# A change to a kernel

A Trainium2 kernel in raw Bass. Each change is traced through the code before it is run; then its result is given, and at the end why.

## The inputs

From the reference program:

~~~python
kernel_name = 'mk_adj_ffn_d2_adj_r2_13e86f'
~~~

The reference program's inputs, by name, type and shape:

~~~text
x: float32 [128, 128, 128]
adj: int32 [128, 128]
L0_gnn_W: float32 [128, 128]
L0_gnn_a: float32 [256, 1]
L0_ffn_gamma: float32 [128]
L0_ffn_beta: float32 [128]
L0_ffn_Wr: float32 [128, 8]
L0_ffn_br: float32 [8]
L0_ffn_W1: float32 [8, 128, 256]
L0_ffn_b1: float32 [8, 256]
L0_ffn_W2: float32 [8, 256, 128]
L0_ffn_b2: float32 [8, 128]
L1_gnn_W: float32 [128, 128]
L1_gnn_a: float32 [256, 1]
L1_ffn_router_w: float32 [32, 128]
L1_ffn_router_b: float32 [32]
L1_ffn_W1: float32 [32, 128, 32]
L1_ffn_b1: float32 [32, 32]
L1_ffn_W2: float32 [32, 32, 128]
L1_ffn_b2: float32 [32, 128]
~~~

## The kernel

This version passes the check below. Parts that the changes do not touch are left out, as marked.

~~~python
from contextlib import ExitStack
import concourse.bass as bass
from concourse import mybir
F32 = mybir.dt.float32
F32R = mybir.dt.float32r
BF16 = mybir.dt.bfloat16
I32 = mybir.dt.int32
U32 = mybir.dt.uint32
ALU = mybir.AluOpType
ACT = mybir.ActivationFunctionType
AX = mybir.AxisListType
P = 128
NGRAPH = 128
G = 4
T = G * P
NGROUP = NGRAPH // G
E0, H0 = 8, 256
C0 = H0 // P
E1, H1 = 32, 32
NCH = E1 * H1 // P
SLOTS = 8
assert E0 == SLOTS and NCH == SLOTS
EPS = 1e-5
SLOPE = (0.2, 0.01)
MASKED = -1e30
LAG = dict(A=0, a=1, B=2, C=3, D=4, E=5, e=6, F=7, M=8, O=9)
NITER = NGROUP + LAG["O"]
NTURN = NGROUP + LAG["F"] - LAG["C"]
FIRST = 12
class At:
    def __init__(self, j, p, lag, total=NGROUP):
        self.j, self.p, self.lag, self.total = j, p, lag, total
        self.n = 2 * j + (p - lag)
        self.fixed = isinstance(j, int)
    @property
    def par(self):
        return (self.p - self.lag) % 2
    @property
    def half(self):
        return self.j + (self.p - self.lag) // 2
    def live(self):
        return not self.fixed or 0 <= self.n < self.total
    def before(self, k):
        return At(self.j, self.p, self.lag + k, self.total)
    def count(self, per, k):
        if not self.fixed:
            return per * self.n + k
        if self.n < 0:
            return None
        return per * self.total if self.n >= self.total else per * self.n + k
def stages(j, p):
    at = {k: At(j, p, lag) for k, lag in LAG.items()}
    at["W"] = At(j, p, LAG["C"], NTURN)
    return at
def program(nc, x, adj, W_0, a_0, gamma, beta, Wr, br, W1_0, b1_0, W2_0, b2_0,
            W_1, a_1, rw, rb, W1_1, b1_1, W2_1, b2_1, out):
    ctx = ExitStack()
    with ctx:
        def sb(name, shape, dt=F32):
            return ctx.enter_context(nc.sbuf_tensor(name, shape, dt))
        def pb(name):
            return ctx.enter_context(nc.psum_tensor(name, [P, T], F32))
        sems = {}
        def sem(name):
            if name not in sems:
                sems[name] = ctx.enter_context(nc.semaphore(name))
            return sems[name]
        def after(eng, name, g, per=1, k=1):
            v = g.count(per, k)
            if v is not None:
                eng.wait_ge(sem(name), v)
        def settle():
            nc.vector.memset(spare[:, :], 0.0)
        WCOL = 3 * E1
        NWB = 4
        ident = sb("ident", [P, P])
        identb = sb("identb", [P, P], BF16)
        mask = [sb(f"mask{l}", [P, P], BF16) for l in range(2)]
        Wg = [sb(f"Wg{l}", [P, P + 1]) for l in range(2)]
        wa = sb("wa", [P, 2, 2])
        ones = sb("ones", [P, P])
        wa2rep = [sb(f"wa2rep{l}", [P, P]) for l in range(2)]
        gcol = sb("gcol", [P, 1])
        bcol = sb("bcol", [P, 1])
        b1col = sb("b1col", [P, E0 * C0])
        b1row = sb("b1row", [E0 * C0, P])
        wr_sb = sb("wr_sb", [P, E0])
        brow = sb("brow", [P, E0])
        rw_row = sb("rw_row", [E1, P])
        rwT = sb("rwT", [P, E1])
        rbrow = sb("rbrow", [P, E1])
        iota_i = sb("iota_i", [P, E1], I32)
        iota = sb("iota", [P, E1])
        spare = sb("spare", [P, 1])
        eps = sb("eps", [P, G])
        neghalf = sb("neghalf", [P, G])
        w1hi = sb("w1hi", [P, E0 * H0], F32R)
        w1lo = sb("w1lo", [P, E0 * H0], F32R)
        w2hi = sb("w2hi", [P, E0 * C0, P], F32R)
        w2lo = sb("w2lo", [P, E0 * C0, P], F32R)
        b2col = sb("b2col", [P, E0])
        b2row = sb("b2row", [E0, P])
        v1hi = sb("v1hi", [P, E1 * H1], F32R)
        v1lo = sb("v1lo", [P, E1 * H1], F32R)
        v2hi = sb("v2hi", [P, NCH, P], F32R)
        v2lo = sb("v2lo", [P, NCH, P], F32R)
        c2 = sb("c2", [64, P], F32R)
        sel = sb("sel", [WCOL, E1 * H1], F32R)
        x0 = [sb(f"x0_{p}", [P, G, P]) for p in range(2)]
        x0k = [sb(f"x0k_{p}", [P, G, P]) for p in range(2)]
        x1 = [sb(f"x1_{p}", [P, G, P]) for p in range(2)]
        x2 = [sb(f"x2_{p}", [P, G, P]) for p in range(2)]
        prT = {k: sb(f"prT{k}", [P, T]) for k in "BF"}
        st = {k: sb(f"st{k}", [P, G, 6]) for k in "ACEF"}
        mv = {k: sb(f"mv{k}", [P, G, 2]) for k in "ACEF"}
        ve = {k: sb(f"ve{k}", [P, G]) for k in "ACEF"}
        rs = {k: sb(f"rs{k}", [P, G]) for k in "ACEF"}
        v2t = sb("v2t", [P, 4, G])
        xn = {k: sb(f"xn{k}", [P, G, P]) for k in "AE"}
        xn["C"], xn["F"] = xn["A"], xn["E"]
        xnT = {k: sb(f"xnT{k}", [P, T]) for k in "ACEF"}
        hg = {k: [sb(f"hg{k}{p}", [P, G, P]) for p in range(2)] for k in "AE"}
        s1 = {k: sb(f"s1{k}", [P, G]) for k in "AE"}
        tt = {k: sb(f"tt{k}", [P, G, P]) for k in "AE"}
        em = {k: sb(f"em{k}", [P, G]) for k in "AE"}
        sc = {k: sb(f"sc{k}", [P, G, P]) for k in "AE"}
        pr = {k: sb(f"pr{k}", [P, G, P]) for k in "BF"}
        rsum = {k: sb(f"rsum{k}", [P, G]) for k in "BF"}
        rinv = {k: sb(f"rinv{k}", [P, G]) for k in "BF"}
        z = {k: sb(f"z{k}", [P, G, P]) for k in "BF"}
        zneg = sb("zneg", [P, G, P])
        xhi = {k: [sb(f"xhi{k}{p}", [P, T], F32R) for p in range(2)] for k in "CF"}
        xlo = {k: [sb(f"xlo{k}{p}", [P, T], F32R) for p in range(2)] for k in "CF"}
        lg = {"C": sb("lgC", [P, G, E0]), "F": sb("lgF", [P, G, E1])}
        top = {k: sb(f"top{k}", [P, G, 8]) for k in "CF"}
        idx = {k: sb(f"idx{k}", [P, G, 8], U32) for k in "CF"}
        idf = {k: sb(f"idf{k}", [P, G, 2]) for k in "CF"}
        dif = sb("dif", [P, G])
        th = sb("th", [P, G])
        w01 = sb("w01", [P, 2, G])
        oh2 = sb("oh2", [P, 2, G, E0])
        ohw = sb("ohw", [P, 2, G, E0])
        wb = [sb(f"wb{s}", [P, T]) for s in range(NWB)]
        x1n = sb("x1n", [P, G, P])
        wo = sb("wo", [P, G, P])
        woT = [sb(f"woT{p}", [WCOL, T], F32R) for p in range(2)]
        wT = sb("wT", [P, T])
        with ExitStack() as early:
            def raw(name, shape, dt=F32):
                return early.enter_context(nc.sbuf_tensor(name, shape, dt))
            v1raw = raw("v1raw", [P, E1 * H1])
            v2raw = raw("v2raw", [P, NCH, P])
            selraw = raw("selraw", [WCOL, E1 * H1])
            selhi = raw("selhi", [WCOL, E1 * H1], F32R)
            c2raw = raw("c2raw", [64, P])
            c2hi = raw("c2hi", [64, P], F32R)
            w1raw = raw("w1raw", [P, E0 * H0])
# ... lines 158 to 169 left out
        hhi = [[sb(f"hhi{s}{c}", [P, T], F32R) for c in range(C0)] for s in range(2)]
        hlo = [[sb(f"hlo{s}{c}", [P, T], F32R) for c in range(C0)] for s in range(2)]
        ym = [sb(f"ym{s}", [P, T]) for s in range(2)]
        acc = [sb(f"acc{p}", [P, T]) for p in range(2)]
        ZB = [pb("Z0"), pb("Z1")]
        YB = pb("Y")
        OB = pb("O")
        TP0 = pb("TP0")
        TP1 = pb("TP1")
        HB = pb("H")
        SB = pb("S")
        TPB = dict(A=TP0, B=TP0, C=TP0, E=TP1, F=TP1)
        def g4(t):
            return t[:, :].rearrange("p (g f) -> p g f", g=G)
        def each(body):
            def run(eng, before={}):
                for i in range(FIRST):
                    if i in before:
                        before[i]()
                    body(i // 2, i % 2)
                with eng.Fori(FIRST // 2, NGROUP // 2) as j:
                    for p in range(2):
                        body(j, p)
                for i in range(NGROUP, NITER):
                    body(i // 2, i % 2)
            return run
        def h3(k):
            return (HB if k == "A" else TP1)[:, 0:(G - 1) * (P + 1)].rearrange("p (g f) -> p g f", g=G - 1)
        def h4(k):
            n = "AE".index(k) * (P + 1)
            return TP0[:, n:n + P + 1]
        def half_bank(s, c):
            return ZB[(s + c) % 2]
        def chunk_bank(s):
            return ZB[s % 2]
        def l2_done(eng, g, s):
            if s >= 2:
                after(eng, "d_l2", g, E0, s - 1)
            else:
                after(eng, "d_l2", g.before(1), E0, E0 + s - 1)
        def m2_done(eng, g, s):
            if s >= 2:
                after(eng, "m_l2", g, NCH, s - 1)
            else:
                after(eng, "m_l2", g.before(1), NCH, NCH + s - 1)
        NGRAPHIN, NMIXIN, NMIX2IN = 5, 10, 4
        wrows = nc.dram_tensor("wrows", [2, E0, T], F32, kind="Internal").ap()
        xg = x.rearrange("(n g) t f -> n t g f", g=G)
        og = out.rearrange("(n g) t f -> n t g f", g=G)
        block = ctx.enter_context(nc.Block())
        @block.sync
        def _(sp):
            def graph_const(dst, src):
                sp.dma_start(dst, src).then_inc(sem("graph_in"), 16)
            def mix_const(dst, src):
                sp.dma_start(dst, src).then_inc(sem("mix_in"), 16)
            def mix2_const(dst, src):
                sp.dma_start(dst, src).then_inc(sem("mix2_in"), 16)
            graph_const(adj_i[:, :], adj)
            graph_const(Wg[0][:, 0:P], W_0)
            graph_const(Wg[1][:, 0:P], W_1)
            for l, a in enumerate((a_0, a_1)):
                graph_const(arow[:, l, :, :], a.rearrange("(o k f) u -> o k (f u)", o=1, k=2).broadcast_to([P, 2, P]))
            def load_first():
                mix_const(b1row[:, :], b1_0.rearrange("e (c p) -> (e c) p", c=C0))
                mix_const(b2row[:, :], b2_0)
                mix_const(rw_row[:, :], rw)
                mix_const(gcol[:, :], gamma.rearrange("(p u) -> p u", u=1))
                mix_const(bcol[:, :], beta.rearrange("(p u) -> p u", u=1))
                mix_const(wr_sb[:, :], Wr)
                mix_const(brow[:, :], br.rearrange("(u e) -> u e", u=1).broadcast_to([P, E0]))
                mix_const(rbrow[:, :], rb.rearrange("(u e) -> u e", u=1).broadcast_to([P, E1]))
                mix_const(w1raw[:, :].rearrange("p (e h) -> p e h", e=E0), W1_0.rearrange("e d h -> d e h"))
                mix_const(w2raw[:, :, :], W2_0.rearrange("e (c p) d -> p (e c) d", c=C0))
            def load_second():
                mix2_const(v1raw[:, :].rearrange("p (e h) -> p e h", e=E1), W1_1.rearrange("e d h -> d e h"))
                mix2_const(v2raw[:, :, :], W2_1.rearrange("(c q) h d -> (q h) c d", c=NCH))
                for r in range(2):
                    mix2_const(c2raw[32 * r:32 * r + 32, :], b2_1)
                for r in range(2):
                    sp.dma_start(selraw[32 * r:32 * r + 32, :].rearrange("e (f h) -> e f h", f=E1),
                                 b1_1.rearrange("e (u h) -> e u h", u=1).broadcast_to([E1, E1, H1])).then_inc(sem("b1_in"), 16)
            def load(g):
                if g.before(2).live():
                    sp.wait_ge(sem(f"kept{g.par}"), 16 * g.half)
                sp.dma_start(x0[g.par][:, :, :], xg[g.n]).then_inc(sem(f"x0_in{g.par}"), 16)
            def spread(g, e):
                if e == 0:
                    after(sp, "w_out", g, 16, 16)
                elif e >= NWB:
                    after(sp, "ym", g, E0, e - NWB + 1)
                elif e >= 2:
                    after(sp, "ym", g.before(1), E0, E0 + e - NWB + 1)
                sp.dma_start(wb[e % NWB][:, :], wrows[g.par, e:e + 1, :].broadcast_to([P, T])).then_inc(sem(f"wb_in{e % NWB}"), 16)
            @each
            def body(j, p):
                g = At(j, p, LAG["A"])
                if g.live():
                    load(g)
                D = At(j, p, LAG["D"])
                if D.live():
                    after(sp, "woT", At(j, p, LAG["D"], NTURN))
                    sp.dma_start(wrows[D.par, :, :], wT[WCOL:WCOL + E0, :]).then_inc(sem("w_out"), 16)
                    for e in range(NWB):
                        spread(D, e)
                g = At(j, p, LAG["a"])
                if g.live():
                    if g.before(2).live():
                        after(sp, "x1", g.before(2))
                    else:
                        after(sp, "xnA", g)
                    sp.dma_start(x0k[g.par][:, :, :], x0[g.par][:, :, :]).then_inc(sem(f"kept{g.par}"), 16)
                if D.live():
                    spread(D, NWB)
                g = At(j, p, LAG["O"])
                if g.live():
                    after(sp, "fin", g)
                    sp.dma_start(og[g.n], fin[g.par][:, :, :]).then_inc(sem(f"stored{g.par}"), 16)
                if D.live():
                    for e in range(NWB + 1, E0):
                        spread(D, e)
            body(sp, {3: load_first, 5: load_second})
            for p in range(2):
                sp.wait_ge(sem(f"stored{p}"), 16 * (NGROUP // 2))
        @block.gpsimd
        def _(pool):
            pool.memset(neghalf[:, :], -0.5)
            pool.memset(eps[:, :], EPS)
            pool.memset(ident[:, :], 0.0).then_inc(sem("zeroed"), 1)
            pool.wait_ge(sem("zeroed"), 1)
            pool.affine_select(out=ident[:, :], in_=ident[:, :], compare_op=ALU.not_equal, fill=1.0, base=0,
                               pattern=[[-1, P]], channel_multiplier=1).then_inc(sem("ident"), 1)
            pool.iota(iota_i[:, :], pattern=[[1, E1]], base=0, channel_multiplier=0).then_inc(sem("iota"), 1)
            def bias_rows():
                pool.wait_ge(sem("b1_in"), 32)
                pool.wait_ge(sem("masked"), 1)
                pool.wait_ge(sem("iota"), 1)
                for r in range(3):
                    if r:
                        pool.wait_ge(sem("sel_raw"), r)
                    part = selraw[32 * r:32 * r + 32, :].rearrange("e (f h) -> e f h", f=E1)
                    pool.affine_select(out=part, in_=part, compare_op=ALU.is_equal, fill=0.0, base=0,
                                       pattern=[[-1, E1], [0, H1]], channel_multiplier=1).then_inc(sem("sel_raw"), 1)
                pool.wait_ge(sem("sel_raw"), 3)
            def first_lo():
                pool.wait_ge(sem("w_hi"), 2)
                pool.tensor_tensor(w2lo[:, :, :], w2raw[:, :, :], w2hi[:, :, :].bitcast(F32),
                                   ALU.subtract).then_inc(sem("w2_lo"), 1)
            def second_lo():
                pool.wait_ge(sem("v_hi"), 1)
                pool.tensor_tensor(v1lo[:, :], v1raw[:, :], v1hi[:, :].bitcast(F32), ALU.subtract)
                pool.tensor_tensor(v2lo[:, :, :], v2raw[:, :, :], v2hi[:, :, :].bitcast(F32),
                                   ALU.subtract).then_inc(sem("v_lo"), 1)
            def rstd(k, g):
                after(pool, f"moments{k}", g)
                pool.tensor_tensor(ve[k][:, :], mv[k][:, :, 1], eps[:, :], ALU.add).then_inc(sem(f"var_eps{k}"), 1)
                after(pool, f"var_eps{k}", g)
                if k != "C":
                    after(pool, f"xn{k}", g.before(1))
                    pool.tensor_tensor(rs[k][:, :], ve[k][:, :], neghalf[:, :], ALU.pow).then_inc(sem(f"rstd{k}"), 1)
                    return
                c = [v2t[:, n, :] for n in range(4)]
                pool.tensor_tensor(c[0], ve[k][:, :], neghalf[:, :], ALU.pow).then_inc(sem("second"), 1)
                after(pool, "second", g, 5, 1)
                pool.tensor_tensor(c[1], c[0], c[0], ALU.mult).then_inc(sem("second"), 1)
                after(pool, "second", g, 5, 2)
                pool.tensor_tensor(c[2], c[1], mv[k][:, :, 1], ALU.mult).then_inc(sem("second"), 1)
                after(pool, "second", g, 5, 3)
                pool.tensor_tensor(c[1], c[2], eps[:, :], ALU.add).then_inc(sem("second"), 1)
                after(pool, "second", g, 5, 4)
                pool.tensor_tensor(c[3], c[1], neghalf[:, :], ALU.pow).then_inc(sem("second"), 1)
                after(pool, "second", g, 5, 5)
                after(pool, f"xn{k}", g.before(1))
                pool.tensor_tensor(rs[k][:, :], c[0], c[3], ALU.mult).then_inc(sem(f"rstd{k}"), 1)
            def round_rest(k, g):
                after(pool, f"xhi{k}", g)
                user, n = ("d_l1", E0 * C0) if k == "C" else ("m_l1", NCH)
                after(pool, user, g.before(2), n, n)
                pool.tensor_tensor(xlo[k][g.par][:, :], xnT[k][:, :], xhi[k][g.par][:, :].bitcast(F32),
                                   ALU.subtract).then_inc(sem(f"xlo{k}"), 1)
            @each
            def body(j, p):
                at = stages(j, p)
                for s in range(SLOTS):
                    g = at["D"]
                    if g.live():
                        after(pool, "hhi1", g, E0, s + 1)
                        l2_done(pool, g, s)
                        pool.tensor_tensor(hlo[s % 2][1][:, :], hid[s % 2][1][:, :], hhi[s % 2][1][:, :].bitcast(F32),
                                           ALU.subtract).then_inc(sem("hlo1"), 1)
                    for k, slot in (("C", 2), ("F", 4), ("E", 5)):
                        if s == slot and at[k].live():
                            rstd(k, at[k])
                    if s == 6 and at["F"].live():
                        round_rest("F", at["F"])
                    g, e = (at["D"].before(1), SLOTS - 1) if s == 0 else (at["D"], s - 1)
                    if g.live() and e >= 1:
                        after(pool, "ym", g, SLOTS, e + 1)
                        if e >= 2:
                            after(pool, "ysum", g, SLOTS - 1, e - 1)
                        to = acc[g.par]
                        pool.tensor_tensor(to[:, :], to[:, :], ym[e % 2][:, :], ALU.add).then_inc(sem("ysum"), 1)
                    if s == 0 and at["A"].live():
                        rstd("A", at["A"])
                    if s == 5 and at["a"].live():
                        g = at["a"]
                        after(pool, "rowmaxA", g)
                        pool.tensor_tensor(sc["A"][:, :, :], sc["A"][:, :, :], em["A"][:, :].unsqueeze(2).broadcast_to([P, G, P]),
                                           ALU.subtract).then_inc(sem("scoreA"), 1)
                    if s == 6 and at["C"].live():
                        round_rest("C", at["C"])
                    g = at["C"]
                    if s == 3 and g.live():
                        after(pool, "x1", g)
                        after(pool, "x2", g.before(2))
                        pool.tensor_tensor(x1[g.par][:, :, :], x1n[:, :, :], ones[:, :].unsqueeze(1).broadcast_to([P, G, P]),
                                           ALU.mult).then_inc(sem("x1c"), 1)
            body(pool, {4: first_lo, 6: bias_rows, 7: second_lo})
        @block.scalar
        def _(act):
            def xT_out(k, g):
                after(act, f"xn_ps{k}", g)
                if k in "AE":
                    after(act, f"s_ps{k}", g.before(1))
                else:
                    after(act, f"lg_ps{k}", g.before(1))
                    after(act, f"xlo{k}", g.before(1))
                if k == "C":
                    act.activation(xnT[k][:, :], TPB[k][:, :], ACT.Identity, scale=gcol[:, 0:1],
                                   bias=bcol[:, 0:1]).then_inc(sem(f"xnT{k}"), 1)
                else:
                    act.activation(xnT[k][:, :], TPB[k][:, :], ACT.Copy).then_inc(sem(f"xnT{k}"), 1)
            def round_rows(k, g):
                after(act, f"xnT{k}", g)
                user, n = ("d_l1", E0 * C0) if k == "C" else ("m_l1", NCH)
                after(act, user, g.before(2), n, n)
                act.activation(xhi[k][g.par][:, :], xnT[k][:, :], ACT.Copy).then_inc(sem(f"xhi{k}"), 1)
            def h_out(k, g):
                after(act, f"h_ps{k}", g)
                after(act, f"att_ps{'B' if k == 'A' else 'F'}", g.before(2))
                act.activation(hg[k][g.par][:, 0:G - 1, :], h3(k)[:, :, 0:P], ACT.Copy)
                act.activation(hg[k][g.par][:, G - 1, :], h4(k)[:, 0:P], ACT.Copy).then_inc(sem(f"h{k}"), 1)
            def prT_out(k, g):
                after(act, f"pr_ps{k}", g)
                after(act, f"att_ps{k}", g.before(1))
                act.activation(prT[k][:, :], TP1[:, :], ACT.Copy).then_inc(sem(f"prT{k}"), 1)
            def exps(at):
                for k, src in (("F", "E"), ("B", "A")):
                    g = at[k]
                    if g.live():
                        after(act, f"score{src}", g)
                        after(act, f"pr_ps{k}", g.before(1))
                        after(act, f"rsum{k}", g.before(1))
                        act.activation(pr[k][:, :, :], sc[src][:, :, :], ACT.Exp).then_inc(sem(f"pr{k}"), 1)
                g = at["C"]
                if g.live():
                    after(act, "zneg", g)
                    act.activation(zneg[:, :, :], zneg[:, :, :], ACT.Exp).then_inc(sem("eneg"), 1)
            @each
            def body(j, p):
                at = stages(j, p)
                for s in range(SLOTS):
                    g = at["D"]
                    if g.live():
                        for c in range(C0):
                            n = C0 * s + c
                            after(act, "d_l1", g, E0 * C0, n + 1)
                            if s >= 2:
                                after(act, f"hlo{c}", g, E0, s - 1)
                            else:
                                after(act, f"hlo{c}", g.before(1), E0, E0 + s - 1)
                            act.activation(hid[s % 2][c][:, :], half_bank(s, c)[:, :], ACT.Gelu,
# ... lines 442 to 451 left out
                    g = at["M"].before(1)
                    if s == 0 and g.live():
                        after(act, "m_l2", g, NCH, NCH)
                        after(act, "out_ps", g.before(1))
# ... lines 456 to 458 left out
                    if s == 1:
                        for k in "ae":
                            after(act, f"s1{k.upper()}", at[k])
                        for k in "ae":
                            if at[k].live():
                                h_out(k.upper(), at[k])
                    if s == 2 and at["A"].live():
                        xT_out("A", at["A"])
                    if s == 2 and at["F"].live():
                        prT_out("F", at["F"])
                    if s == 4:
# ... lines 470 to 473 left out
                    if s == 5:
                        if at["C"].live():
                            round_rows("C", at["C"])
                        if at["F"].live():
                            xT_out("F", at["F"])
                    if s == 6 and at["F"].live():
                        round_rows("F", at["F"])
                    if s == 6 and at["C"].live():
                        after(act, "dif", at["C"])
                        act.activation(th[:, :], dif[:, :], ACT.Tanh, scale=0.5).then_inc(sem("tanh"), 1)
# ... lines 484 to 495 left out
            def round_weights():
                act.wait_ge(sem("mix_in"), 16 * NMIXIN)
                act.activation(w1hi[:, :], w1raw[:, :], ACT.Copy).then_inc(sem("w_hi"), 1)
                act.activation(w2hi[:, :, :], w2raw[:, :, :], ACT.Copy).then_inc(sem("w_hi"), 1)
            def round_second():
                act.wait_ge(sem("mix2_in"), 16 * NMIX2IN)
                act.activation(v1hi[:, :], v1raw[:, :], ACT.Copy)
                act.activation(v2hi[:, :, :], v2raw[:, :, :], ACT.Copy).then_inc(sem("v_hi"), 1)
            def columns():
                act.wait_ge(sem("cols"), 1)
            body(act, {3: round_weights, 4: columns, 6: round_second})
        @block.vector
        def _(dve):
            steps = [0]
            def link(ins):
                steps[0] += 1
                ins.then_inc(sem("setup_v"), 1)
                dve.wait_ge(sem("setup_v"), steps[0])
# ... lines 514 to 521 left out
            for l in range(2):
                dve.tensor_scalar(mask[l][:, :], adj_m[:, l, :], -MASKED, None, ALU.mult)
            link(dve.reduce_sum(wa[:, :, :], wprod[:, :, :, :], AX.X))
            for l in range(2):
                dve.tensor_copy(Wg[l][:, P:P + 1], wa[:, l, 0:1])
                dve.tensor_scalar(wa2rep[l][:, :], ones[:, :], wa[:, l, 1:2], None, ALU.mult)
            dve.wait_ge(sem("ident"), 1)
            dve.tensor_copy(identb[:, :], ident[:, :]).then_inc(sem("graph_consts"), 1)
            def mask_rows():
                dve.memset(selraw[64:WCOL, :], MASKED).then_inc(sem("masked"), 1)
                dve.wait_ge(sem("iota"), 1)
                dve.tensor_copy(iota[:, :], iota_i[:, :])
            def columns():
                dve.wait_ge(sem("cols_ps"), 1)
                dve.tensor_copy(rwT[:, :], YB[:, 0:E1])
                dve.tensor_copy(b2col[:, :], YB[:, E1 + E0 * C0:E1 + E0 * C0 + E0])
                dve.tensor_copy(b1col[:, :], YB[:, E1:E1 + E0 * C0]).then_inc(sem("cols"), 1)
            def first_weights():
                dve.wait_ge(sem("w_hi"), 1)
                dve.tensor_tensor(w1lo[:, :], w1raw[:, :], w1hi[:, :].bitcast(F32), ALU.subtract).then_inc(sem("w1_lo"), 1)
                columns()
            def biases():
                dve.wait_ge(sem("sel_raw"), 3)
                dve.wait_ge(sem("mix2_in"), 16 * NMIX2IN)
                dve.tensor_copy(c2hi[:, :], c2raw[:, :])
                link(dve.tensor_copy(selhi[:, :], selraw[:, :]))
                dve.tensor_copy(c2[0:32, :], c2hi[0:32, :].bitcast(F32))
                dve.tensor_tensor(c2[32:64, :], c2raw[32:64, :], c2hi[32:64, :].bitcast(F32), ALU.subtract)
                dve.tensor_copy(sel[0:32, :], selhi[0:32, :].bitcast(F32))
                dve.tensor_tensor(sel[32:64, :], selraw[32:64, :], selhi[32:64, :].bitcast(F32), ALU.subtract)
                dve.tensor_copy(sel[64:WCOL, :], selhi[64:WCOL, :].bitcast(F32)).then_inc(sem("biases"), 1)
            def biases_and_weights():
                biases()
                dve.wait_ge(sem("v_lo"), 1)
            def stats(k, g, xin):
                for n in range(G):
                    last = dve.bn_stats(st[k][:, n, :], xin[:, n, :])
                last.then_inc(sem(f"stats{k}"), 1)
                after(dve, f"stats{k}", g)
                after(dve, f"rstd{k}", g.before(1))
                settle()
                for n in range(G):
                    last = dve.bn_aggr(mv[k][:, n, :], st[k][:, n, :])
                last.then_inc(sem(f"moments{k}"), 1)
            def norm(k, g, xin):
                after(dve, f"rstd{k}", g)
                after(dve, f"xn_ps{k}", g.before(1))
                for n in range(G):
                    last = dve.tensor_scalar(xn[k][:, n, :], xin[:, n, :], mv[k][:, n, 0:1], rs[k][:, n:n + 1],
                                             ALU.subtract, ALU.mult)
                last.then_inc(sem(f"xn{k}"), 1)
            def s1_out(k, g):
                after(dve, f"h_ps{k}", g)
                after(dve, f"raw{k}", g.before(1))
                dve.tensor_copy(s1[k][:, 0:G - 1], h3(k)[:, :, P])
                dve.tensor_copy(s1[k][:, G - 1:G], h4(k)[:, P:P + 1]).then_inc(sem(f"s1{k}"), 1)
            def raw_scores(k, g):
                after(dve, f"s1{k}", g)
                after(dve, f"s_ps{k}", g)
                after(dve, f"leaky{k}", g.before(1))
                dve.tensor_tensor(tt[k][:, :, :], g4(SB), s1[k][:, :].unsqueeze(2).broadcast_to([P, G, P]),
                                  ALU.add).then_inc(sem(f"raw{k}"), 1)
            def scores(k, g):
                l = "AE".index(k)
                after(dve, f"raw{k}", g)
                after(dve, f"pr{'B' if k == 'A' else 'F'}", g.before(1))
                dve.scalar_tensor_tensor(sc[k][:, :, :], tt[k][:, :, :], SLOPE[l], tt[k][:, :, :], ALU.mult,
                                         ALU.max).then_inc(sem(f"leaky{k}"), 1)
# ... lines 590 to 596 left out
            def row_sums(k, g):
                after(dve, f"pr{k}", g)
                dve.reduce_sum(rsum[k][:, :], pr[k][:, :, :], AX.X).then_inc(sem(f"rsum{k}"), 1)
                after(dve, f"rsum{k}", g)
                after(dve, f"z{k}", g.before(1))
                dve.reciprocal(rinv[k][:, :], rsum[k][:, :]).then_inc(sem(f"rinv{k}"), 1)
            def attended(k, g):
                after(dve, f"rinv{k}", g)
                after(dve, f"att_ps{k}", g)
                if k == "B":
                    after(dve, "x1a", g.before(1))
                dve.tensor_tensor(z[k][:, :, :], g4(HB), rinv[k][:, :].unsqueeze(2).broadcast_to([P, G, P]),
                                  ALU.mult).then_inc(sem(f"z{k}"), 1)
                after(dve, f"z{k}", g)
            def logits(k, g, bias, n):
                after(dve, f"lg_ps{k}", g)
                dve.tensor_tensor(lg[k][:, :, :], SB[:, 0:G * n].rearrange("p (g e) -> p g e", g=G),
                                  bias[:, :].unsqueeze(1).broadcast_to([P, G, n]), ALU.add).then_inc(sem(f"lg{k}"), 1)
                after(dve, f"lg{k}", g)
                settle()
# ... lines 617 to 627 left out
            def body(j, p):
                at = stages(j, p)
                A, B, C, D, E, F, M, O, W = (at[k] for k in "ABCDEFMOW")
                for s in range(SLOTS):
                    if s == 5 and F.live():
                        after(dve, "xn_psE", E.before(1))
                        norm("F", F, x3[F.par])
                    if s == 5 and at["a"].live():
                        scores("A", at["a"])
                    if s == 7 and E.live():
                        after(dve, "xn_psF", F)
                        norm("E", E, x2[E.par])
                    if s == 1:
                        after(dve, "h_psE", at["e"])
                        for k in "ae":
                            if at[k].live():
                                s1_out(k.upper(), at[k])
                        if at["a"].live():
                            raw_scores("A", at["a"])
                    if D.live():
                        after(dve, "hhi0", D, E0, s + 1)
                        l2_done(dve, D, s)
                        dve.tensor_tensor(hlo[s % 2][0][:, :], hid[s % 2][0][:, :], hhi[s % 2][0][:, :].bitcast(F32),
                                          ALU.subtract).then_inc(sem("hlo0"), 1)
                    if M.live():
                        after(dve, "relu", M, NCH, s + 1)
                        m2_done(dve, M, s)
                        dve.scalar_tensor_tensor(rlo[s % 2][:, :], chunk_bank(s)[:, :], 0.0,
                                                 rhi[s % 2][:, :].bitcast(F32), ALU.max,
                                                 ALU.subtract).then_inc(sem("rlo"), 1)
                    g, e = (D.before(1), SLOTS - 1) if s == 0 else (D, s - 1)
                    if g.live():
                        after(dve, "d_l2", g, E0, e + 1)
                        after(dve, f"wb_in{e % NWB}", g, 32, 16 * (e // NWB + 1))
                        if e == 0:
                            after(dve, "y_ps", g.before(2))
                            to = acc[g.par]
                        else:
                            to = ym[e % 2]
                            if e >= 3:
                                after(dve, "ysum", g, SLOTS - 1, e - 2)
                            else:
                                after(dve, "ysum", g.before(1), SLOTS - 1, SLOTS - 1 + min(e - 2, 0))
                        dve.scalar_tensor_tensor(to[:, :], YB[:, :], b2col[:, e:e + 1], wb[e % NWB][:, :], ALU.add,
                                                 ALU.mult).then_inc(sem("ym"), 1)
                    if s == 0 and A.live():
                        dve.wait_ge(sem(f"x0_in{A.par}"), 16 * (A.half + 1))
                        stats("A", A, x0[A.par])
                        after(dve, "xn_psC", C.before(1))
                        norm("A", A, x0[A.par])
                    if s == 1:
                        if at["e"].live():
                            raw_scores("E", at["e"])
                        if C.live():
                            after(dve, "x1c", C.before(1))
                            dve.wait_ge(sem(f"kept{C.par}"), 16 * (C.half + 1))
                            dve.scalar_tensor_tensor(x1n[:, :, :], z["B"][:, :, :], 0.0, x0k[C.par][:, :, :], ALU.max,
                                                     ALU.add).then_inc(sem("x1a"), 1)
                            after(dve, "x1a", C)
                            after(dve, "eneg", C)
                            dve.scalar_tensor_tensor(x1n[:, :, :], zneg[:, :, :], 1.0, x1n[:, :, :],
                                                     ALU.subtract, ALU.add).then_inc(sem("x1"), 1)
                            after(dve, "x1", C)
                            stats("C", C, x1n)
                    if s == 2:
                        if F.live():
                            row_sums("F", F)
                        if B.live():
                            row_sums("B", B)
                        if O.live():
                            after(dve, "out_ps", O)
                            if O.before(2).live():
                                dve.wait_ge(sem(f"stored{O.par}"), 16 * O.half)
                            dve.tensor_tensor(fin[O.par][:, :, :], g4(TP0), x3[O.par][:, :, :], ALU.add).then_inc(sem("fin"), 1)
                    if s == 3:
                        if F.live():
                            attended("F", F)
                            after(dve, "fin", F.before(2))
                            dve.scalar_tensor_tensor(x3[F.par][:, :, :], z["F"][:, :, :], 0.0, x2[F.par][:, :, :], ALU.max,
                                                     ALU.add).then_inc(sem("x3"), 1)
                        if C.live():
                            after(dve, "xn_psA", A)
                            norm("C", C, x1n)
                        if E.live():
                            after(dve, "y_ps", E)
                            after(dve, "x3", E.before(2))
                            dve.tensor_tensor(x2[E.par][:, :, :], g4(TP0), x1[E.par][:, :, :], ALU.add).then_inc(sem("x2"), 1)
                        if F.live():
                            after(dve, "x3", F)
                            stats("F", F, x3[F.par])
                    if s == 4:
                        if E.live():
                            after(dve, "x2", E)
                            stats("E", E, x2[E.par])
                    if s == 5:
                        if C.live():
                            logits("C", C, brow, E0)
                            after(dve, "tanh", C.before(1))
                            dve.tensor_tensor(dif[:, :], top["C"][:, :, 0], top["C"][:, :, 1], ALU.subtract).then_inc(sem("dif"), 1)
                            after(dve, "idfC", C)
                            for n in range(2):
                                dve.tensor_tensor(oh2[:, n, :, :], iota[:, 0:E0].unsqueeze(1).broadcast_to([P, G, E0]),
                                                  idf["C"][:, :, n:n + 1].broadcast_to([P, G, E0]),
                                                  ALU.is_equal).then_inc(sem("oh2"), 1)
                    if s == 6:
                        if F.live():
# ... lines 734 to 736 left out
                            for r in range(3):
                                op = ALU.not_equal if r == 2 else ALU.is_equal
                                last = dve.tensor_tensor(wo[:, :, r * E1:(r + 1) * E1],
                                                         iota[:, :].unsqueeze(1).broadcast_to([P, G, E1]),
                                                         idf["F"][:, :, 0:1].broadcast_to([P, G, E1]), op)
                            last.then_inc(sem("ohc"), 1)
                        if C.live():
                            after(dve, "tanh", C)
                            dve.tensor_scalar(w01[:, 0, :], th[:, :], 0.5, 0.5, ALU.mult, ALU.add)
                            dve.tensor_scalar(w01[:, 1, :], th[:, :], -0.5, 0.5, ALU.mult, ALU.add).then_inc(sem("w01"), 1)
                            after(dve, "w01", C)
                            after(dve, "oh2", C, 2, 2)
# ... lines 749 to 753 left out
                            dve.tensor_tensor(wo[:, :, WCOL:WCOL + E0], ohw[:, 0, :, :], ohw[:, 1, :, :],
                                              ALU.add).then_inc(sem("wcat"), 1)
                    if s == 7:
                        if B.live():
                            attended("B", B)
                            after(dve, "x1", B.before(1))
                            dve.tensor_scalar(zneg[:, :, :], z["B"][:, :, :], 0.0, None, ALU.min).then_inc(sem("zneg"), 1)
                        if at["e"].live():
                            scores("E", at["e"])
            body(dve, {1: mask_rows, 4: first_weights, 7: biases_and_weights})
        @block.tensor
        def _(pe):
            pe.wait_ge(sem("ident"), 1)
            pe.wait_ge(sem("graph_consts"), 1)
            def columns():
                pe.wait_ge(sem("mix_in"), 16 * NMIXIN)
                pe.transpose(YB[:, 0:E1], rw_row[:, :], ident[0:E1, 0:E1])
                pe.transpose(YB[:, E1:E1 + E0 * C0], b1row[:, :], ident[0:E0 * C0, 0:E0 * C0])
                pe.transpose(YB[:, E1 + E0 * C0:E1 + E0 * C0 + E0], b2row[:, :],
                             ident[0:E0, 0:E0]).then_inc(sem("cols_ps"), 1)
            def weights():
                columns()
                pe.wait_ge(sem("cols"), 1)
                pe.wait_ge(sem("w1_lo"), 1)
                pe.wait_ge(sem("w2_lo"), 1)
            def second_weights():
                pe.wait_ge(sem("biases"), 1)
                pe.wait_ge(sem("v_lo"), 1)
            def turn(bank, src, done, n=P):
                for q in range(G):
                    last = pe.transpose(bank[0:n, q * P:(q + 1) * P], src[:, q, :], ident[:, :])
                last.then_inc(sem(done), 1)
            def rows(k, g):
                after(pe, f"xn{k}", g)
                turn(TPB[k], xn[k], f"xn_ps{k}")
            def front_h(k, g):
                l = "AE".index(k)
                after(pe, f"xnT{k}", g)
                for q in range(G):
                    to = h3(k)[:, q, :] if q < G - 1 else h4(k)
                    last = pe.matmul(to, xnT[k][:, q * P:(q + 1) * P], Wg[l][:, :], start=(q in (0, G - 1)),
                                     stop=(q >= G - 2), skip_group_check=True)
                last.then_inc(sem(f"h_ps{k}"), 1)
            def front_s(k, g):
                l = "AE".index(k)
                pe.matmul(SB[:, :], wa2rep[l][:, :], xnT[k][:, :], start=True, stop=False)
                pe.matmul(g4(SB), identb[:, :], mask[l][:, :].unsqueeze(1).broadcast_to([P, G, P]), start=False,
                          stop=True).then_inc(sem(f"s_ps{k}"), 1)
            def attend(k, src, g):
                after(pe, f"prT{k}", g)
                for q in range(G):
                    last = pe.matmul(HB[:, q * P:(q + 1) * P], prT[k][:, q * P:(q + 1) * P], hg[src][g.par][:, q, 0:P],
                                     start=(q == 0), stop=(q == G - 1), skip_group_check=True)
                last.then_inc(sem(f"att_ps{k}"), 1)
            def route(k, g, w, n):
                after(pe, f"xnT{k}", g)
                for q in range(G):
                    last = pe.matmul(SB[:, q * n:(q + 1) * n], xnT[k][:, q * P:(q + 1) * P], w[:, :],
                                     start=(q == 0), stop=(q == G - 1), skip_group_check=True)
                last.then_inc(sem(f"lg_ps{k}"), 1)
            @each
            def body(j, p):
                at = stages(j, p)
                A, B, C, D, E, F, M, O, W = (at[k] for k in "ABCDEFMOW")
                def split(out_, w_hi, w_lo, k, g, stop, done):
                    hi, lo = xhi[k][g.par], xlo[k][g.par]
                    pe.matmul(out_[:, :], w_hi, hi[:, :], start=True, stop=False)
                    pe.matmul(out_[:, :], w_lo, hi[:, :], start=False, stop=False)
                    last = pe.matmul(out_[:, :], w_hi, lo[:, :], start=False, stop=stop)
                    if stop:
                        last.then_inc(sem(done), 1)
                def first_layer(s, c):
                    n = C0 * s + c
                    if c == 0:
                        after(pe, "gelu", D, E0 * C0, C0 * s)
                    else:
                        after(pe, "rlo", M, NCH, s)
                    w = slice(n * P, (n + 1) * P)
                    split(half_bank(s, c), w1hi[:, w], w1lo[:, w], "C", D, True, "d_l1")
                def second_layer(g, e):
                    if e == 0:
                        after(pe, "ym", g.before(1), E0, E0)
                    else:
                        after(pe, "ym", g, E0, e)
                    for c in range(C0):
# ... lines 839 to 853 left out
                def free(bank, n):
                    for m, (name, g) in enumerate(users[bank]):
                        after(pe, name, g if m < n else g.before(1))
                def second_chunk(g, c):
                    if c == 0:
                        after(pe, "oT", g.before(1))
                    after(pe, "rlo", g, NCH, c + 1)
                    pe.matmul(OB[:, :], v2hi[:, c, :], rhi[c % 2][:, :], start=(c == 0), stop=False)
                    pe.matmul(OB[:, :], v2lo[:, c, :], rhi[c % 2][:, :], start=False, stop=False)
                    last = pe.matmul(OB[:, :], v2hi[:, c, :], rlo[c % 2][:, :], start=False, stop=False)
                    if c == NCH - 1:
                        last = pe.matmul(OB[:, :], c2[:, :], woT[g.par][0:2 * E1, :], start=False, stop=True)
                    last.then_inc(sem("m_l2"), 1)
                for s in range(SLOTS):
                    if D.live():
# ... lines 869 to 871 left out
                        first_layer(s, 1)
                    chunk = (M.before(1), NCH - 1) if s == 0 else (M, s - 1)
                    if chunk[0].live() and D.live():
                        second_chunk(*chunk)
                    if s == 1:
# ... lines 877 to 890 left out
                    if M.live():
# ... lines 892 to 894 left out
                        if D.live():
                            after(pe, "gelu", D, E0 * C0, C0 * s + 1)
                        else:
                            after(pe, "gelu", D.before(1), E0 * C0, E0 * C0)
                        after(pe, "rlo", M, NCH, max(s - 1, 0))
                        w = slice(s * P, (s + 1) * P)
                        zb = chunk_bank(s)
                        split(zb, v1hi[:, w], v1lo[:, w], "F", M, False, None)
                        pe.matmul(zb[:, :], sel[:, w], woT[M.par][0:WCOL, :], start=False, stop=True).then_inc(sem("m_l1"), 1)
                    if chunk[0].live() and not D.live():
                        second_chunk(*chunk)
                    g, e = (D.before(1), SLOTS - 1) if s == 0 else (D, s - 1)
                    if g.live():
                        second_layer(g, e)
                    if s == 1 and at["e"].live():
                        free("S", 1)
                        front_s("E", at["e"])
                    if s == 1 and A.live():
                        free("TP0", 2)
                        rows("A", A)
                    if s == 2:
                        if F.live():
# ... lines 917 to 935 left out
                    if s == 4:
                        if C.live():
                            free("TP0", 5)
                            rows("C", C)
                        if B.live():
                            free("TP1", 2)
                            after(pe, "prB", B)
                            turn(TP1, pr["B"], "pr_psB")
                    if s == 5:
                        if F.live():
                            free("TP1", 3)
                            rows("F", F)
                        if C.live():
                            free("S", 2)
# ... lines 950 to 957 left out
                    if s == 7:
                        if E.live():
                            free("TP1", 4)
                            rows("E", E)
                        if W.live():
                            free("TP0", 6)
# ... lines 964 to 967 left out
_INS = ["x", "adj", "L0_gnn_W", "L0_gnn_a", "L0_ffn_gamma", "L0_ffn_beta", "L0_ffn_Wr", "L0_ffn_br", "L0_ffn_W1",
        "L0_ffn_b1", "L0_ffn_W2", "L0_ffn_b2", "L1_gnn_W", "L1_gnn_a", "L1_ffn_router_w", "L1_ffn_router_b",
        "L1_ffn_W1", "L1_ffn_b1", "L1_ffn_W2", "L1_ffn_b2"]
def kernel(**inputs):
# ... lines 972 to 976 left out
    for name in _INS:
        a = np.ascontiguousarray(inputs[name])
        arrays[f"in_{name}"] = a
        args.append(nc.dram_tensor(f"in_{name}", a.shape, mybir.dt.from_np(a.dtype), kind="ExternalInput").ap())
    o = nc.dram_tensor("out", [NGRAPH, P, P], F32, kind="ExternalOutput").ap()
# ... lines 982 to 985 left out
~~~

## The check

Each version is built for the chip and then run in the instruction-level simulator with its race detector on. The run must end, and the outputs must be finite and agree with the reference within bounds. A version can fail by a data race, a semaphore race, a deadlock, NaN or inf, wrong values, a read of memory that it has not written, or a refusal by the build. The simulator fills memory that was never written with NaN and refuses most reads of bytes that still belong to an earlier tile. The race detector takes semaphore waits and drains, with what follows from them, as order. Queue order serves between TensorE's matmuls and transposes, except in the row-tile case below; on another engine it does not order a compute instruction's write after an earlier compute instruction's read, whatever the distance. It also counts as data races, when nothing orders them, two engines on one PSUM bank and 32-partition quadrant, reads included; two matmuls from different row tiles of one tiling mode into one bank and quadrant; and two Pool instructions in which different Q7 cores both read or both write the same 16 partitions, the cores being counted from each operand's start partition. A wait on an engine's compute instruction covers its earlier compute instructions. Most reads of SBUF or PSUM bytes last written under another tensor's name are refused, padding included.

## Change 1, to the kernel above

~~~diff
--- before.py
+++ after.py
@@ -107,6 +107,7 @@
         c2 = sb("c2", [64, P], F32R)
         sel = sb("sel", [WCOL, E1 * H1], F32R)
         x0 = [sb(f"x0_{p}", [P, G, P]) for p in range(2)]
+        row = [sb(f"row_{p}", [P, G], U32) for p in range(2)]
         x0k = [sb(f"x0k_{p}", [P, G, P]) for p in range(2)]
         x1 = [sb(f"x1_{p}", [P, G, P]) for p in range(2)]
         x2 = [sb(f"x2_{p}", [P, G, P]) for p in range(2)]
@@ -214,6 +215,7 @@
                 after(eng, "m_l2", g.before(1), NCH, NCH + s - 1)
         NGRAPHIN, NMIXIN, NMIX2IN = 5, 10, 4
         wrows = nc.dram_tensor("wrows", [2, E0, T], F32, kind="Internal").ap()
+        xrows = x.rearrange("n t f -> (n t) f")
         xg = x.rearrange("(n g) t f -> n t g f", g=G)
         og = out.rearrange("(n g) t f -> n t g f", g=G)
         block = ctx.enter_context(nc.Block())
@@ -251,7 +253,7 @@
                                  b1_1.rearrange("e (u h) -> e u h", u=1).broadcast_to([E1, E1, H1])).then_inc(sem("b1_in"), 16)
             def load(g):
                 if g.before(2).live():
-                    sp.wait_ge(sem(f"kept{g.par}"), 16 * g.half)
+                    after(sp, "xnA", g.before(2))
                 sp.dma_start(x0[g.par][:, :, :], xg[g.n]).then_inc(sem(f"x0_in{g.par}"), 16)
             def spread(g, e):
                 if e == 0:
@@ -272,13 +274,6 @@
                     sp.dma_start(wrows[D.par, :, :], wT[WCOL:WCOL + E0, :]).then_inc(sem("w_out"), 16)
                     for e in range(NWB):
                         spread(D, e)
-                g = At(j, p, LAG["a"])
-                if g.live():
-                    if g.before(2).live():
-                        after(sp, "x1", g.before(2))
-                    else:
-                        after(sp, "xnA", g)
-                    sp.dma_start(x0k[g.par][:, :, :], x0[g.par][:, :, :]).then_inc(sem(f"kept{g.par}"), 16)
                 if D.live():
                     spread(D, NWB)
                 g = At(j, p, LAG["O"])
@@ -300,6 +295,21 @@
             pool.affine_select(out=ident[:, :], in_=ident[:, :], compare_op=ALU.not_equal, fill=1.0, base=0,
                                pattern=[[-1, P]], channel_multiplier=1).then_inc(sem("ident"), 1)
             pool.iota(iota_i[:, :], pattern=[[1, E1]], base=0, channel_multiplier=0).then_inc(sem("iota"), 1)
+            for p in range(2):
+                pool.iota(row[p][:, :], pattern=[[P, G]], base=p * T, channel_multiplier=1).then_inc(sem(f"rows{p}"), 1)
+            def fetch(g):
+                if g.before(2).live():
+                    pool.wait_ge(sem(f"kept{g.par}"), 16 * G * g.half)
+                    after(pool, "x1", g.before(2))
+                    pool.wait_ge(sem("iota"), 1)
+                    pool.tensor_scalar(row[g.par][:, :], row[g.par][:, :], float(2 * T), None,
+                                       ALU.add).then_inc(sem(f"rows{g.par}"), 1)
+                pool.wait_ge(sem(f"rows{g.par}"), g.half + 1)
+                pool.wait_ge(sem("iota"), 1)
+                for q in range(G):
+                    pool.indirect_dma_start(out=x0k[g.par][:, q, :], out_offset=None, in_=xrows[:, :],
+                                            in_offset=bass.IndirectOffsetOnAxis(ap=row[g.par][:, q:q + 1], axis=0)
+                                            ).then_inc(sem(f"kept{g.par}"), 16)
             def bias_rows():
                 pool.wait_ge(sem("b1_in"), 32)
                 pool.wait_ge(sem("masked"), 1)
@@ -371,6 +381,8 @@
                         pool.tensor_tensor(to[:, :], to[:, :], ym[e % 2][:, :], ALU.add).then_inc(sem("ysum"), 1)
                     if s == 0 and at["A"].live():
                         rstd("A", at["A"])
+                    if s == 3 and at["a"].live():
+                        fetch(at["a"])
                     if s == 5 and at["a"].live():
                         g = at["a"]
                         after(pool, "rowmaxA", g)
@@ -680,7 +692,7 @@
                             raw_scores("E", at["e"])
                         if C.live():
                             after(dve, "x1c", C.before(1))
-                            dve.wait_ge(sem(f"kept{C.par}"), 16 * (C.half + 1))
+                            dve.wait_ge(sem(f"kept{C.par}"), 16 * G * (C.half + 1))
                             dve.scalar_tensor_tensor(x1n[:, :, :], z["B"][:, :, :], 0.0, x0k[C.par][:, :, :], ALU.max,
                                                      ALU.add).then_inc(sem("x1a"), 1)
                             after(dve, "x1a", C)
~~~

### Trace

1. The diff, hunk by hunk.
- Hunk 1: new SBUF tensors `row[0]`, `row[1]`, shape [128, 4], U32, 16 bytes per partition each.
- Hunk 2: DRAM view `xrows`, x as [128·128, 128].
- Hunk 3: `load` on SP waits on `xnA` of `g.before(2)` instead of `kept{par}` before overwriting `x0[par]`.
- Hunk 4: the SP copy `x0 -> x0k` goes, with its waits on `x1` and `xnA` and its `kept` increment of 16.
- Hunk 5: two Pool iotas into `row[p]` (semaphores `rows0`, `rows1`); `fetch` adds 2T to `row` and issues four indirect DMAs into `x0k[par][:, q, :]`, each +16 on `kept{par}`.
- Hunk 6: `fetch(at["a"])` is called at Pool slot 3.
- Hunk 7: the DVE wait on `kept` becomes `16 * G * (C.half + 1)`.

2. Indices. The iota gives `row[p][t, q] = p*512 + 128*q + t`. Group n, graph q, row t of `xg` is flat row (4n+q)·128 + t = 512n + 128q + t. Groups 0 and 1 match with base 0 and 512. For n ≥ 2, `g.before(2).live()` holds and 1024 is added: n=2 gives 1024 + 128q + t, n=31 gives 512 + 15·1024 + 384 + 127 = 16383 at most, the last row of 16384. In the `Fori` trips (iterations 12 to 31, n = 11 to 30) `live()` is always true, which is correct there. All values stay below 2^24, so an fp32 add is exact. `x0k[par][t, q, :]` receives the same bytes as the removed copy gave it.

3. Semaphore `rows{par}`. The iota makes it 1. For `At(j, p, 1)`: p=1 gives n=2j, par 0, half j; p=0 gives n=2j−1, par 1, half j−1, so half = n//2. Group n waits for `half + 1`: n=0 needs 1 (iota), n=2 needs 2 (iota plus one add), n=31 needs 16 (iota plus 15 adds). Each DMA set is thereby ordered after the write of its indices. Is the add at n=2 ordered after the iota? The wait `rows0 >= 1` in fetch n=0 came earlier on Pool. Increment k+1 is issued only after Pool has passed the wait for k, so each wait has one way to be met.

4. Does the add overwrite `row[par]` while group n−2's DMAs still read it? `pool.wait_ge(sem(f"kept{g.par}"), 16 * G * g.half)`: n=2 waits for 64, all four DMAs of group 0; n=30 waits for 960. That line closes it.

5. Semaphore `kept{par}` with four DMAs in flight. The Trainium skill, DMA: Bandwidth & Descriptors, warns that when DMAs in flight share a semaphore, a partial count can be filled by a later DMA. Both waits here are multiples of 64, the full sum of a group. DVE waits `64*(C.half+1)` for group m: 64 for m=0, 1024 for m=31. Could group m+2's increments reach the semaphore before that DVE wait passes? Fetch m+2 first runs `after(pool, "x1", g.before(2))`, needing `x1 >= m+1`, and DVE increments `x1` for m after its `kept` wait. Pool's own wait precedes its next four DMAs. No wait is met by an ambiguous set.

6. `x0k` overwrite. The reader of `x0k[par]` for group n−2 is the `x1a` instruction on DVE; `x1` for the same group follows it behind `after(dve, "x1a", C)`. The wait on `x1` in `fetch` therefore covers that read. The four DMAs write disjoint column ranges q·128 to q·128+127. Every byte is written under the name `x0k` before the first read, at group 0, behind `kept0 >= 64`.

7. `x0` overwrite and the removed waits. The remaining printed readers of `x0[par]` are `stats("A", ...)` and `norm("A", ...)` on DVE; `xnA` is incremented by the last norm instruction, which covers the earlier ones. Load n waits `xnA >= n-1`: n=2 needs 1, n=31 needs 30. For `x0_in{par}`, load n is issued after norm n−2, which follows DVE's wait `16*(half+1)` for n−2, so only one load per parity is in flight. SP also loses `after(sp, "x1", ...)` and the early `xnA` wait. Did later SP DMAs lean on them? `spread` for e = 2, 3 and e ≥ 4 waits on `ym`; e = 0, 1 follow `w_out`, behind `woT`, waits that stood ahead of the removed block and are unchanged. In iteration i, the old load carried `kept` of group i−2 and thus `x1` of group i−4, issued in iteration i−1 slot 1. The `wrows` store in iteration i waits on `woT` turn i−4, which runs at `s == 7` of iteration i−1 on PE, later than that point; its increment is in omitted lines. The output store keeps `after(sp, "fin", g)`. `load_first` and `load_second` write bytes with no earlier user printed.

8. Deadlock. Fetch in iteration i handles n = i−1 and waits for `x1` of group i−3, which DVE produces in the same iteration, slot 1 (C = i−3). That step needs `x1c` of group i−4 (Pool slot 3 of iteration i−1), `kept` of group i−3 (fetched in iteration i−2) and `eneg`, from ACT. Pool's `rstd("C")` at slot 2 already waits on `momentsC` for the same group, issued after `x1`, so the new wait is met on arrival. First fetch: iteration 1, no waits beyond `rows0` and `iota`. Last fetch: iteration 32, n=31, `kept1 >= 960`, `x1 >= 30`. No cycle is added.

9. Pool neighbours under the Q7 rule. All new operands start at partition 0 and span 128 partitions, so the iotas and the add use each core on its own 16 partitions, like the surrounding `tensor_tensor` instructions. The preceding `iota_i` write also covers 128 partitions from 0, and `fetch` waits on `iota` besides. `bias_rows` runs its `affine_select` at partitions 32 and 64, where cores counted from the start partition differ from a full-width instruction's. In iteration 6 it starts before slot 0 and ends with `pool.wait_ge(sem("sel_raw"), 3)`, so the later add is ordered after it. Before it, the add of iteration 5 (n=4) is complete by `rows0 >= 3`. Both sides have a wait.

10. Legality. The Trainium skill, GPSIMD Engine Reference, names GPSIMD as the engine for iota and indirect DMA, with no PSUM access; all operands are SBUF or DRAM, source and destination both F32, so no cast. Each gather moves 128 rows of 512 bytes. On a U32 iota, a U32 `tensor_scalar` with a float immediate on Pool, and an indirect DMA inside `Fori`, the Trainium skill does not say; no printed line decides them. SBUF grows by tens of bytes, and the total cannot be formed. Parts of `body`, `kernel`, `logits`, `scores` and `second_layer` are left out and are not guessed at.

11. Weighing. Indices, counts and orderings agree for the first, middle and last trips, and no fault was followed to a failure. The riskiest new access is the gather overwriting `x0k[par]`, closed by `after(pool, "x1", g.before(2))`; next is the in-place add on `row`, closed by the `kept` wait. The residual risks are a build refusal of the U32 Pool instructions and a Q7 conflict counted for the indirect DMA. The forecast is a pass.

Verdict before the run: it passes the check (chance of passing: 70 in 100).

### Result

The version failed with a data race.

~~~text
RaceCondition: Serialization hazard (Pool instruction with Q7 core 2 reading SBUF partitions 32-47 then Pool instruction with Q7 core 0 reading SBUF partitions 32-47): the earlier instruction completes at semaphore $128 >= 128 and engine Pool has only waited for $128 >= 64 when the current instruction issues; two Q7 cores both reading, or both writing, the same 16 SBUF partitions at the same time can corrupt data and hang the Pool engine (seen on trn2 hardware). Make the Pool engine wait for the earlier instruction's completion before it issues the current one.
Earlier instruction:
I-601 :  PL DMACopy out=[dt.float32@x0k_1_set+384:[[512, 128], [1, 128]]] in=[dt.float32@in_x_set:[[128, 16384], [1, 128]], dt.uint32@row_1_set+3:[[4, 128], [1, 1]], R[Pool_last_index_599]] queue=qPoolDynamic mode=Copy oob_is_err=True cce_op=AluOpType.bypass single_packet=False ant_dge_precooked=False  update:S[kept1]+=16
Current instruction:
I-731 :  PL TensorScalarAffineSelect wait:S[sel_raw]>=1 out=[dt.float32@selraw_set+32768:[[1024, 32], [1, 1024]]] in=[R[Pool_zero], dt.float32@selraw_set+32768:[[1024, 32], [1, 1024]]] base=0 pattern=[[-1, 32], [0, 32]] channel_multiplier=1 compare_op=AluOpType.is_equal fill_value=nan  update:S[sel_raw]++1
~~~

## Trying a fix

The message pairs I-601, the gather that reads `row[1]` column 3 and brings `kept1` to 128, with I-731, the `affine_select` of `bias_rows` at r=1. In the gather core 2 reads partitions 32-47; the select starts at partition 32, so core 0 reads them. `$128` is the semaphore `kept1`; the 64 is Pool's own wait. Group 3 is fetched in iteration 4 and `bias_rows` runs before iteration 6, but the next `kept1` wait for 128 stands in that iteration's fetch of group 5. Step 9 checked the adds and left out the index reads of the gathers that `fetch` introduced. By then `kept1` owes 64*2 (groups 1, 3) and `kept0` owes 64*3 (groups 0, 2, 4). `bias_rows`, the only printed Pool work at offset partitions, must wait for both; waiting there leaves other fetches alone.

~~~diff
--- before.py
+++ after.py
@@ -313,4 +313,6 @@
             def bias_rows():
                 pool.wait_ge(sem("b1_in"), 32)
+                pool.wait_ge(sem("kept0"), 16 * G * 3)
+                pool.wait_ge(sem("kept1"), 16 * G * 2)
                 pool.wait_ge(sem("masked"), 1)
                 pool.wait_ge(sem("iota"), 1)
~~~

Both waits ask for full group sums of gathers that Pool has already issued, so they add no cycle, and later gathers follow `sel_raw` at 3. All earlier index reads are then complete before a core changes partitions. Increments for groups 5 and 6 come after the waits, so the counts are unambiguous. What remains is a hidden fault past iteration 6, such as a gather inside the `Fori` or an ordering in left-out lines that leaned on the removed SP copy. Chance of passing: 85 in 100.

The patched version passed the check.

The run confirms that the patched version passes the check; it was not run on a chip. The patch cures the fault: the gathers of all five groups fetched so far, 0 to 4, complete before Pool changes partitions. It gives up, once, the overlap of `bias_rows` with gathers still in flight. The r=0 select starts at partition 0, so the waits could also stand just before r=1. No run tested the `kept0` wait alone.

## Why change 1 failed

The rule comes from the check and the message: when different Q7 cores read the same 16 partitions, Pool has to wait for the earlier instruction's completion, and a gather completes at its `kept` count, not at the `rows` count of the add before it. In the earlier kernel the printed Pool code issued no DMA, and `pool.wait_ge(sem("sel_raw"), r)` covered its earlier compute instructions. The hazard is real on trn2; no run shown decides whether this index read can outlast iteration 5's Pool work on a chip.

The trace in hindsight. Step 9 reached `bias_rows` and closed it too early: "the add of iteration 5 (n=4) is complete by `rows0 >= 3`. Both sides have a wait." It tested only the compute instructions, and its "each core on its own 16 partitions" left the gathers out. Step 4, which holds, had already treated `kept` as the end of their read of `row`. Listing Pool's `kept` waits before iteration 6 would have shown `kept1 >= 64` (fetch 3) and `kept0 >= 128` (fetch 4), against the 128 and 192 that the patched version waits for. Step 11 named "a Q7 conflict counted for the indirect DMA" as a residual risk without tracing it and still forecast a pass.

To carry over. When indirect DMAs are added to the Pool queue, treat their SBUF index operand as a Pool read that lasts until Pool knows the DMA complete. Before a Pool instruction in which a different Q7 core reads 16 partitions of such an index operand, compare the count that Pool's waits, with what follows from them, have established with the full count of every such DMA already issued.
